# Chunk-parallel normalised recurrence with polar-factor weights and feed-forward residual output

A Trainium2 kernel in raw Bass, and a series of changes to it. Each change is traced through the code, then its result is given.

The kernel cuts each sequence into 16 chunks of 32 steps and advances all 128 chunks together, two steps per move, over 35 moves in three passes. After a prologue that normalises rows and iterates the polar factors, PE multiplies states into PSUM banks, DVE combines them with the `UZ` projections, ScalarE takes squares and roots, and Pool forms the feed-forward sums and the `PV` products. At each pass end the final states move through `EDGE` to become the next chunk's start. A last comparison sets `FLAG`, and further sequential passes run if the edges have not settled. All order across engines comes from explicit semaphore counts such as `wt_ready`, `r_ready`, `w_ready` and `uz_copied`.

## The inputs

The reference program's inputs, by name, type and shape:

~~~text
L0_attn_x: float32 [8, 512, 128]
L0_attn_Wq: float32 [128, 128]
L0_attn_Wv: float32 [128, 128]
L0_attn_Wc: float32 [128, 128]
L0_attn_identity: float32 [128]
L0_attn_W_lh: float32 [128, 128]
L0_attn_W_rh: float32 [128, 128]
L0_ffn_theta: float32 [128, 128]
L0_ffn_phi: float32 [128, 128]
L0_ffn_theta_noise: float32 [128, 128]
L0_ffn_phi_noise: float32 [128, 128]
~~~

## The kernel

This version passes the check below. Parts that the changes do not touch are left out, as marked.

~~~python
from contextlib import ExitStack
import math
import concourse.bass as bass
from concourse import mybir
ALU = mybir.AluOpType
ACT = mybir.ActivationFunctionType
F32 = mybir.dt.float32
BF16 = mybir.dt.bfloat16
I32 = mybir.dt.int32
LN_EPS = 1e-5
RMS_EPS = 1e-6
NORM_EPS = 1e-8
POLAR_ITERS = 12
STEPS = 32
FIRST = 25
GUESS_PASSES = 2
TOL = 2e-5
TWO_PI_A = 6.28125
TWO_PI_B = 0.0019350051879882812
TWO_PI_C = 2.0 * math.pi - TWO_PI_A - TWO_PI_B
ROUND = 12582912.0
SIN_MAX = 3.1415925
LN_ITER = 1
def bass_layer(nc, x, Wq, Wv, Wc, identity, W_lh, W_rh, theta, phi, theta_noise, phi_noise, out):
    B, T, C = x.shape
    P = C
    NCHUNK = T // STEPS
    BANK = 512
    BT = BANK // P
    BATCHES = STEPS // BT
    STORES = (4, 8, 12, 16, 20, 24, 28, 30, 32)
    assert P == 128 and B * NCHUNK == P and FIRST % 2 == 1
    E = P + 1
    PITCH = P + 2
    EPS_COL = math.sqrt(RMS_EPS * C)
    MOVES = [(j, p) for p in range(GUESS_PASSES + 1) for j in range(0 if p else FIRST + 1, STEPS, 2)]
    LAST = len(MOVES)
    GUESSES = LAST - STEPS // 2
    def step_of(s):
        return MOVES[s - 1][0] + 1 if s else FIRST
    def ends_pass(s):
        return s > 0 and step_of(s) == STEPS - 1
    def bounds_before(s):
        return sum(ends_pass(i) for i in range(s))
    CHECK = bounds_before(LAST)
    FIRST_PAIR = FIRST // 2
    PAIRS = [*range(FIRST_PAIR + 1, STEPS // 2), *range(FIRST_PAIR + 1)]
    def uz(j):
        return (j // 2) * 3 + (2 if j % 2 else 0)
    def pair_width(q):
        return 2 if q == FIRST_PAIR else 3
    PAIRS_A = {0: (1, 2, 3), 1: (5, 6), 2: (8, 9)}
    PAIRS_B = {0: (4,), 1: (7,), 2: (10,), 3: (11,), 4: (12,), 5: (13,), 6: (14,), 7: (15,)}
    FFN_A = {m: m - 3 for m in range(3, 3 + STEPS // 2)}
    V_A = {10: 2, 11: 4, 12: 6, 13: 8, 14: 10}
    V_B = {8: 0, 9: 1, 10: 3, 11: 5, 12: 7, 13: 9, 14: 11, 15: 12, 16: 13, 17: 14, 18: 15}
    assert GUESSES == 19
    ctx = ExitStack()
    with ctx:
        def sb(name, shape, dt=F32):
            return ctx.enter_context(nc.sbuf_tensor(name, shape, dt))
        def sem(name):
            return ctx.enter_context(nc.semaphore(name))
        bank = [ctx.enter_context(nc.psum_tensor(f"bank{i}", [P, BANK], F32)) for i in range(8)]
        X = sb("X", [P, STEPS, C])
        XN = sb("XN", [P, STEPS, C])
        XF = sb("XF", [P, STEPS, C])
        OUT = sb("OUT", [P, STEPS, C])
        XNT = sb("XNT", [P, STEPS * P])
        VT = sb("VT", [P, STEPS * P])
        UZ = sb("UZ", [P, STEPS // 2 * 3, PITCH])
        W = sb("W", [P, PITCH])
        WMID = sb("WMID", [P, PITCH])
        WT = [sb(f"WT{i}", [P, P]) for i in range(2)]
        WTM = [sb(f"WTM{i}", [P, P]) for i in range(2)]
        EDGE = [sb(f"EDGE{i}", [P, B, NCHUNK]) for i in range(2)]
        DIAG = sb("DIAG", [P, P])
        SQE = sb("SQE", [P, PITCH])
        SQM = sb("SQM", [P, PITCH])
        SSE = sb("SSE", [P, 2])
        SSM = sb("SSM", [P, 1])
        RT = sb("RT", [P, STEPS])
        RINV = sb("RINV", [P, STEPS])
        EINV = sb("EINV", [P, 1])
        EINV2 = sb("EINV2", [P, 1])
        REND = sb("REND", [P, 1])
        RSTART = sb("RSTART", [P, 1])
        SHIFTED = sb("SHIFTED", [P, P])
        E0COL = sb("E0COL", [P, 1])
        PV = sb("PV", [P, 4, P])
        DIFF = sb("DIFF", [P, P])
# ... lines 92 to 94 left out
        SAMES = sb("SAMES", [1, P])
        SAME = sb("SAME", [1, 1])
        FLAG = sb("FLAG", [1, 2], I32)
        STATS = sb("STATS", [P, STEPS, 6])
        MV = sb("MV", [P, STEPS, 2])
        SD = sb("SD", [P, STEPS])
        RSTD = sb("RSTD", [P, STEPS])
        SHIFT = sb("SHIFT", [P, STEPS])
        WQ = sb("WQ", [P, P])
        WV = sb("WV", [P, P])
        WC = sb("WC", [P, P])
        WVT = sb("WVT", [P, P])
        WCT = sb("WCT", [P, P])
        MNT = sb("MNT", [P, 2, P])
        M = sb("M", [P, P])
        O2T = sb("O2T", [P, P])
        OL = sb("OL", [P, P])
        WP = [sb(f"WP{m}", [P, P]) for m in range(2)]
        PX = [sb(f"PX{m}", [P, P]) for m in range(2)]
        PXT = [[sb(f"PXT{m}_{par}", [P, P]) for m in range(2)] for par in range(2)]
        PP = [sb(f"PP{m}", [P, P]) for m in range(2)]
        SSW = sb("SSW", [P, 2])
        NRM = sb("NRM", [P, 2])
        NRE = sb("NRE", [P, 2])
        NRI = sb("NRI", [P, 2])
        ROOT_OF_ONE = sb("ROOT_OF_ONE", [P, 2])
        H0 = sb("H0", [P, 1])
        IDENT = sb("IDENT", [P, P])
        IDENT15 = sb("IDENT15", [P, P])
        ONES = sb("ONES", [P, P])
        ONES16 = sb("ONES16", [P, P], BF16)
        EPS_LN = sb("EPS_LN", [P, 1])
        ANG = sb("ANG", [P, 2, P])
        NOISE = sb("NOISE", [P, 2, P])
        TURN = sb("TURN", [P, 2, P])
        CS = sb("CS", [P, 2 * P])
        FSQ = sb("FSQ", [P, 2, 2, 2 * P])
        FS = sb("FS", [P, 2, 2, P])
        FR = sb("FR", [P, 2, 2, P])
# ... lines 134 to 147 left out
        S = {n: sem(n) for n in names}
# ... lines 149 to 157 left out
        OT = PXT[POLAR_ITERS % 2]
        GRAM, NEXT, NEXTT, PRE = bank[0:2], bank[2:4], bank[4:6], bank[6:8]
        YB, PB, TB, FILL = bank[0:4]
        FB, PJ = bank[4:6], bank[6:8]
        OUT_BANKS, TM = bank[4:7], bank[7]
        def split(ap):
            return ap.rearrange("p (b k) -> p b k", b=B)
        def edge_new(buf):
            return buf[:, :, 1:NCHUNK]
        def edge(buf):
            return buf[:, :, :].rearrange("p b k -> p (b k)")
        def ends(ap):
            return split(ap)[:, :, 0:NCHUNK - 1]
        def tile(j):
            return slice(j * P, (j + 1) * P)
        def state(s):
            return W if s else UZ[:, uz(FIRST), :]
        def stationary(s):
            return edge(EDGE[bounds_before(s) % 2]) if ends_pass(s) else WT[s % 2][:, :]
        def norm_of(s):
            return RSTART[:, 0:1] if ends_pass(s) else RT[:, step_of(s):step_of(s) + 1]
        block = ctx.enter_context(nc.Block())
        @block.sync
        def _(sp):
# ... lines 182 to 187 left out
            for first, last in zip((0, *STORES), STORES):
                sp.wait_ge(S["out_done"], last)
                sp.dma_start(out_view[:, first:last, :], OUT[:, first:last, :]).then_inc(S["stored"], 16)
            sp.wait_ge(S["stored"], 16 * len(STORES))
            sp.wait_ge(S["flag_ready"], 1)
            more = sp.value_load(FLAG[0:1, 0:1], min_val=0, max_val=1)
            with sp.If(more > 0):
                sp.wait_ge(S["redo_out"], (NCHUNK - 1) * STEPS)
                sp.dma_start(out_view, OUT[:, :, :]).then_inc(S["stored"], 16)
                sp.wait_ge(S["stored"], 16 * (len(STORES) + 1))
            sp.end_ifs()
        def further_passes(eng, starts, one_step):
            eng.wait_ge(S["flag_ready"], 1)
            more = eng.value_load(FLAG[0:1, 0:1], min_val=0, max_val=1)
            with eng.If(more > 0):
                starts()
                with eng.Fori(1, NCHUNK) as p:
                    for j in range(STEPS):
                        one_step(p, j)
            eng.end_ifs()
        def redone(p, j):
            return p * STEPS + (j - STEPS)
        @block.gpsimd
        def _(pool):
            pool.memset(IDENT[:, :], 0.0).then_inc(S["ident_ready"], 1)
            pool.wait_ge(S["ident_ready"], 1)
            pool.affine_select(out=IDENT[:, :], in_=IDENT[:, :], compare_op=ALU.not_equal, fill=1.0, base=0,
                               pattern=[[-1, P]], channel_multiplier=1).then_inc(S["ident_ready"], 1)
            for src, dst in ((theta, ANG[:, 0, :]), (phi, ANG[:, 1, :]),
                             (theta_noise, NOISE[:, 0, :]), (phi_noise, NOISE[:, 1, :])):
                pool.dma_start(dst, src).then_inc(S["ang_loaded"], 16)
            pool.dma_start(H0[:, :], identity.rearrange("(c a) -> c a", a=1)).then_inc(S["h0_loaded"], 16)
            for b in range(BATCHES):
                pool.wait_ge(S["rstd_done"], b + 1)
                for t in (b * BT, b * BT + 3):
                    pool.tensor_scalar(XN[:, t, :], X[:, t, :], MV[:, t, 0:1], RSTD[:, t:t + 1],
                                       ALU.subtract, ALU.mult).then_inc(S["xn_pool"], 1)
            def end_scaled(e):
                pool.wait_ge(einv_ready, e + 1)
                pool.tensor_scalar(DIAG[:, :], IDENT[:, :], EINV[:, 0:1], None, ALU.mult).then_inc(diag_ready, 1)
            def ffn_sum(f):
                pool.wait_ge(S["ffn_sq"], f + 1)
                if f >= 2:
                    pool.wait_ge(S["ffn_root"], f - 1)
                pool.tensor_tensor(FS[:, f % 2, :, :], FSQ[:, f % 2, :, 0:P], FSQ[:, f % 2, :, P:2 * P],
                                   ALU.add).then_inc(S["ffn_sum"], 1)
            def ffn_added(f):
                pool.wait_ge(S["ffn_root"], f + 1)
                pool.tensor_tensor(XF[:, 2 * f:2 * f + 2, :], X[:, 2 * f:2 * f + 2, :], FR[:, f % 2, :, :],
                                   ALU.add).then_inc(S["xf_done"], 1)
            end_scaled(0)
            for f in range(STEPS // 2):
                if f == FFN_A[GUESSES - 1]:
                    end_scaled(1)
                ffn_sum(f)
                if f:
                    ffn_added(f - 1)
            ffn_added(STEPS // 2 - 1)
            pool.wait_ge(wt_ready, GUESSES + 1)
            pool.tensor_tensor(SIZE2[:, :], edge(EDGE[(CHECK + 1) % 2]), edge(EDGE[(CHECK + 1) % 2]),
                               ALU.mult).then_inc(S["size2_done"], 1)
            pool.wait_ge(S["v_copied"], BATCHES)
            for j in range(STEPS):
                m = GUESSES + j // 2
                if j % 2:
                    pool.wait_ge(wt_ready, m + 2)
                    wt = WT[(m + 1) % 2]
                else:
                    pool.wait_ge(wtm_ready, j // 2 + 1)
                    wt = WTM[m % 2]
                if j >= 4:
                    pool.wait_ge(S["y_done"], j - 3)
                pool.tensor_tensor(PV[:, j % 4, :], VT[:, tile(j)], wt[:, :], ALU.mult).then_inc(S["pv_done"], 1)
            def again(p, j):
                pool.wait_ge(S["redo_wt"], redone(p, j) + 1)
                pool.tensor_tensor(PV[:, 0, :], VT[:, tile(j)], WT[0][:, :], ALU.mult).then_inc(S["redo_pv"], 1)
            further_passes(pool, lambda: None, again)
        @block.scalar
        def _(act):
            act.dma_start(WP[1][:, :], W_rh).then_inc(S["wp_loaded"], 16)
            act.wait_ge(S["ones_ready"], 1)
            act.activation(ROOT_OF_ONE[:, 0:1], ONES[:, 0:1], ACT.Sqrt)
            act.wait_ge(S["polar_tot"], 1)
            act.activation(NRM[:, :], PRE[0][:, 0:2], ACT.Sqrt).then_inc(S["polar_nrm"], 1)
            def rows_normalised(b, k):
                if 0 <= b < BATCHES:
                    act.wait_ge(S["shift_done"], b + 1)
                    t = b * BT + k
                    act.activation(XN[:, t, :], X[:, t, :], ACT.Identity, bias=SHIFT[:, t:t + 1],
                                   scale=RSTD[:, t:t + 1]).then_inc(S["xn_act"], 1)
            def xt_copied(b):
                act.wait_ge(S["xt_done"], b + 1)
                act.copy(XNT[:, b * BANK:(b + 1) * BANK], PRE[b % 2][:, :]).then_inc(S["xt_copied"], 1)
# ... lines 281 to 311 left out
            xt_copied(BATCHES - 1)
            def root_of_state(s):
                act.wait_ge(ss_ready, s + 1)
                if not ends_pass(s) or s == LAST:
                    j = step_of(s)
                    act.activation(RT[:, j:j + 1], SSE[:, s % 2:s % 2 + 1], ACT.Sqrt,
                                   scale=1.0 / C).then_inc(r_ready, 1)
                    return
                e = bounds_before(s)
                act.wait_ge(einv_ready, e + 1)
                act.activation(REND[:, :], SSE[:, s % 2:s % 2 + 1], ACT.Sqrt,
                               scale=EINV2[:, 0:1]).then_inc(rend_ready, 1)
                act.wait_ge(S["e0_placed"], 1)
                act.wait_ge(shifted, e + 1)
                act.activation(RSTART[:, :], FILL[:, P:P + 1], ACT.Identity,
                               bias=E0COL[:, 0:1]).then_inc(r_ready, 1)
            def norm_of_state(s):
                if s == 0:
                    act.wait_ge(S["u_first_copied"], 1)
                else:
                    act.wait_ge(w_ready, s)
                act.activation(SQE[:, 0:E], state(s)[:, 0:E], ACT.Square,
                               accum_out=SSE[:, s % 2:s % 2 + 1]).then_inc(ss_ready, 1)
                root_of_state(s)
            def pair_copied(i):
                q = PAIRS[i]
                n = pair_width(q)
                act.wait_ge(S["uz_done"], i + 1)
                act.copy(UZ[:, uz(2 * q):uz(2 * q) + n, 0:P],
                         PJ[i % 2][:, 0:n * P].rearrange("p (a c) -> p a c", a=n)).then_inc(S["uz_copied"], 1)
            def v_copied(b):
                act.wait_ge(S["v_done"], 2 * b + 2)
                act.copy(VT[:, b * BANK:(b + 1) * BANK], PJ[b % 2][:, :]).then_inc(S["v_copied"], 1)
            def ffn_squared(f):
                act.wait_ge(S["ffn_done"], f + 1)
                if f >= 2:
                    act.wait_ge(S["ffn_sum"], f - 1)
                act.activation(FSQ[:, f % 2, :, :], FB[f % 2][:, :].rearrange("p (a c) -> p a c", a=2),
                               ACT.Square).then_inc(S["ffn_sq"], 1)
            def ffn_root(f):
                act.wait_ge(S["ffn_sum"], f + 1)
                if f >= 2:
                    act.wait_ge(S["xf_done"], f - 1)
                act.activation(FR[:, f % 2, :, :], FS[:, f % 2, :, :], ACT.Sqrt).then_inc(S["ffn_root"], 1)
            norm_of_state(0)
            pair_copied(0)
            for m in range(LAST):
# ... lines 359 to 361 left out
                else:
                    act.wait_ge(mid_ready, m + 1)
                    act.activation(SQM[:, 0:E], WMID[:, 0:E], ACT.Square, accum_out=SSM[:, 0:1]).then_inc(ssm_ready, 1)
                    act.wait_ge(ssm_ready, m + 1)
                act.activation(RT[:, j:j + 1], SSM[:, 0:1], ACT.Sqrt, scale=1.0 / C).then_inc(rm_ready, 1)
                norm_of_state(m + 1)
                for i in (*PAIRS_A.get(m, ()), *PAIRS_B.get(m, ())):
# ... lines 369 to 376 left out
            def again(p, j):
                act.wait_ge(S["redo_w"], redone(p, j) + 1)
                act.activation(SQE[:, 0:E], W[:, 0:E], ACT.Square, accum_out=SSE[:, 0:1]).then_inc(S["redo_ss"], 1)
                act.wait_ge(S["redo_ss"], redone(p, j) + 1)
                act.activation(RT[:, j:j + 1], SSE[:, 0:1], ACT.Sqrt, scale=1.0 / C).then_inc(S["redo_r"], 1)
            further_passes(act, lambda: None, again)
        @block.vector
        def _(dve):
# ... lines 385 to 388 left out
            for b in (YB, PB):
                dve.memset(b[:, P:E], 0.0).then_inc(S["eps_ready"], 1)
            dve.memset(UZ[:, :, P:E], EPS_COL).then_inc(S["eps_ready"], 1)
            for i in range(2):
                dve.memset(EDGE[i][:, :, 0:1], 0.0).then_inc(S["edge_init"], 1)
            dve.wait_ge(S["ident_ready"], 2)
            dve.tensor_scalar(IDENT15[:, :], IDENT[:, :], 1.5, None, ALU.mult).then_inc(S["id15_ready"], 1)
            dve.wait_ge(S["wp_loaded"], 2 * 16)
            for m in range(2):
# ... lines 398 to 400 left out
            dve.wait_ge(S["polar_nrm"], 1)
            dve.tensor_scalar(NRE[:, :], NRM[:, :], NORM_EPS, None, ALU.add).then_inc(S["polar_nre"], 1)
            dve.wait_ge(S["polar_nre"], 1)
            dve.reciprocal(NRI[:, :], NRE[:, :]).then_inc(S["polar_inv"], 1)
            dve.wait_ge(S["polar_inv"], 1)
            dve.wait_ge(S["wp_transposed"], 1)
            for m in range(2):
                dve.tensor_scalar(PX[m][:, :], WP[m][:, :], NRI[:, m:m + 1], None,
                                  ALU.mult).then_inc(S["px_copied"], 1)
            for m in range(2):
                dve.tensor_scalar(PXT[0][m][:, :], PRE[1][:, m * P:(m + 1) * P], NRI[:, m:m + 1], None,
                                  ALU.mult).then_inc(pxt_copied[m], 1)
            def angles_sum():
                dve.wait_ge(S["ang_loaded"], 4 * 16)
                dve.tensor_tensor(ANG[:, :, :], ANG[:, :, :], NOISE[:, :, :], ALU.add).then_inc(S["ang_sum"], 1)
            def angles_shifted():
                dve.wait_ge(S["ang_sum"], 1)
                dve.tensor_scalar(ANG[:, 0, :], ANG[:, 0, :], math.pi / 2, None, ALU.add).then_inc(S["ang_sum"], 1)
            def turns():
                dve.wait_ge(S["ang_sum"], 2)
                dve.tensor_scalar(TURN[:, :, :], ANG[:, :, :], 0.5 / math.pi, ROUND, ALU.mult,
                                  ALU.add).then_inc(S["turn_a"], 1)
            def turns_rounded():
                dve.wait_ge(S["turn_a"], 1)
                dve.tensor_scalar(TURN[:, :, :], TURN[:, :, :], ROUND, None, ALU.subtract).then_inc(S["turn_b"], 1)
            def turns_off(n, part):
                dve.wait_ge(S["turn_b"], 1)
                if n:
                    dve.wait_ge(S["turn_c"], n)
                dve.scalar_tensor_tensor(out=ANG[:, :, :], in0=TURN[:, :, :], scalar=-part, in1=ANG[:, :, :],
                                         op0=ALU.mult, op1=ALU.add).then_inc(S["turn_c"], 1)
            def angles_clipped():
                dve.wait_ge(S["turn_c"], 3)
                dve.tensor_scalar(ANG[:, :, :], ANG[:, :, :], SIN_MAX, -SIN_MAX, ALU.min,
                                  ALU.max).then_inc(S["turn_d"], 1)
            def place_h0():
                dve.wait_ge(S["h0_loaded"], 16)
                dve.wait_ge(S["edge_init"], 2)
                for i in range(2):
                    dve.tensor_scalar(EDGE[i][:, :, 0:1], EDGE[i][:, :, 0:1], H0[:, 0:1], None,
                                      ALU.add).then_inc(S["h0_placed"], 1)
            def place_shift():
                dve.memset(SHIFTED[:, :], 0.0).then_inc(S["shift_placed"], 1)
                dve.wait_ge(S["shift_placed"], 1)
                dve.tensor_copy(split(SHIFTED[:, :])[:, :, 1:NCHUNK],
                                ends(IDENT[:, :])).then_inc(S["shift_placed"], 1)
            def place_e0():
                dve.tensor_reduce(E0COL[:, :], split(IDENT[:, :])[:, :, 0], mybir.AxisListType.X,
                                  ALU.add).then_inc(S["e0_placed"], 1)
            def weights_transposed():
                dve.wait_ge(S["w_transposed"], 1)
                dve.tensor_copy(WVT[:, :], PRE[1][:, 2 * P:3 * P]).then_inc(S["wt_copied"], 1)
                dve.tensor_copy(WCT[:, :], PRE[1][:, 3 * P:4 * P]).then_inc(S["wt_copied"], 1)
            def row_stats(b):
                if 0 <= b < BATCHES:
                    dve.wait_ge(x_loaded[b], 16)
                    for t in range(b * BT, (b + 1) * BT):
                        dve.bn_stats(STATS[:, t, :], X[:, t, :]).then_inc(S["stats_done"], 1)
            def row_mean_var(b):
                if 0 <= b < BATCHES:
                    for t in range(b * BT, (b + 1) * BT):
                        dve.wait_ge(S["stats_done"], t + 1)
                        dve.bn_aggr(MV[:, t, :], STATS[:, t, :]).then_inc(S["mv_done"], 1)
            def row_rstd(b):
                if 0 <= b < BATCHES:
                    dve.wait_ge(S["sd_done"], b + 1)
                    dve.reciprocal(RSTD[:, b * BT:(b + 1) * BT],
                                   SD[:, b * BT:(b + 1) * BT]).then_inc(S["rstd_done"], 1)
            def rows_normalised(b):
                if 0 <= b < BATCHES:
                    dve.wait_ge(S["rstd_done"], b + 1)
                    t = b * BT + 1
                    dve.scalar_tensor_tensor(out=SHIFT[:, t:t + 2], in0=MV[:, t:t + 2, 0], scalar=-1.0,
                                             in1=RSTD[:, t:t + 2], op0=ALU.mult,
                                             op1=ALU.mult).then_inc(S["shift_done"], 1)
            dve.wait_ge(S["id15_ready"], 1)
            for it in range(POLAR_ITERS):
                for m in range(2):
                    dve.wait_ge(S["gram_done"], it * 2 + m + 1)
                    dve.scalar_tensor_tensor(out=PP[m][:, :], in0=GRAM[m][:, 0:P], scalar=-0.5,
                                             in1=IDENT15[:, :], op0=ALU.mult, op1=ALU.add).then_inc(S["pp_done"], 1)
                    if it and m == 0 or it == POLAR_ITERS - 1:
                        dve.wait_ge(S["px_transposed"], it * 2 - 1 + m)
# ... lines 484 to 516 left out
            dve.wait_ge(S["nt_done"], 1)
            dve.tensor_copy(MNT[:, 1, :], GRAM[1][:, 0:P]).then_inc(S["nt_copied"], 1)
            def transposed(s):
                dve.wait_ge(t_done, s + 1)
                if ends_pass(s):
                    dve.wait_ge(S["h0_placed"], 2)
                    dve.tensor_copy(edge_new(EDGE[bounds_before(s) % 2]), ends(TB[:, 0:P])).then_inc(wt_ready, 1)
                else:
                    if s >= GUESSES + 3:
                        dve.wait_ge(S["pv_done"], step_of(s) - 3)
                    dve.tensor_copy(WT[s % 2][:, :], TB[:, 0:P]).then_inc(wt_ready, 1)
            def end_prepared(s):
                j = step_of(s)
                dve.wait_ge(r_ready, s + 1)
                dve.reciprocal(EINV[:, :], RT[:, j:j + 1])
                dve.reciprocal(EINV2[:, :], SSE[:, s % 2:s % 2 + 1]).then_inc(einv_ready, 1)
            def mid(m, j):
                dve.wait_ge(S["eps_ready"], 3)
                dve.wait_ge(S["uz_copied"], min(m, len(PAIRS) - 1) + 1)
                dve.wait_ge(r_ready, m + 1)
                dve.wait_ge(y1_done, m + 1)
                dve.scalar_tensor_tensor(out=WMID[:, 0:E], in0=UZ[:, uz(j), 0:E], scalar=norm_of(m),
                                         in1=YB[:, 0:E], op0=ALU.mult, op1=ALU.add).then_inc(mid_ready, 1)
            def mid_norm(m):
                dve.wait_ge(mid_ready, m + 1)
                dve.tensor_tensor_reduce(out=SQM[:, 0:E], in0=WMID[:, 0:E], in1=WMID[:, 0:E], scale=1.0,
                                         scalar=0.0, op0=ALU.mult, op1=ALU.add,
                                         accum_out=SSM[:, 0:1]).then_inc(ssm_ready, 1)
            def second(m, j):
                dve.wait_ge(y2_done, m + 1)
                dve.scalar_tensor_tensor(out=PB[:, 0:P], in0=UZ[:, uz(j) + 1, 0:P], scalar=norm_of(m),
                                         in1=PB[:, 0:P], op0=ALU.mult, op1=ALU.add).then_inc(pre_ready, 1)
            def end(m, j):
                dve.wait_ge(pre_ready, m + 1)
                dve.wait_ge(rm_ready, m + 1)
                dve.scalar_tensor_tensor(out=W[:, 0:E], in0=UZ[:, uz(j + 1), 0:E], scalar=RT[:, j:j + 1],
                                         in1=PB[:, 0:E], op0=ALU.mult, op1=ALU.add).then_inc(w_ready, 1)
            def mid_transposed(m, j):
                dve.wait_ge(tm_done, j // 2 + 1)
                if j >= 4:
                    dve.wait_ge(S["pv_done"], j - 3)
                dve.tensor_copy(WTM[m % 2][:, :], TM[:, 0:P]).then_inc(wtm_ready, 1)
            def inverses(m, j):
                dve.wait_ge(rm_ready, m + 1)
                dve.wait_ge(r_ready, m + 2)
                dve.reciprocal(RINV[:, j:j + 2], RT[:, j:j + 2]).then_inc(S["rinv_done"], 1)
            def written(j):
                dve.wait_ge(S["xf_done"], j // 2 + 1)
                dve.wait_ge(S["rinv_done"], j // 2 + 1)
                dve.wait_ge(S["y_done"], j + 1)
                dve.scalar_tensor_tensor(out=OUT[:, j, :], in0=OUT_BANKS[j % 3][:, 0:P], scalar=RINV[:, j:j + 1],
                                         in1=XF[:, j, :], op0=ALU.mult, op1=ALU.add).then_inc(S["out_done"], 1)
            transposed(0)
            for m in range(GUESSES):
                j = MOVES[m][0]
                mid(m, j)
                mid_norm(m)
                second(m, j)
                if ends_pass(m + 1):
                    end_prepared(m)
                end(m, j)
                transposed(m + 1)
            for m in range(GUESSES, LAST):
                j = MOVES[m][0]
                mid(m, j)
                second(m, j)
                mid_transposed(m, j)
                end(m, j)
                if j:
                    written(j - 1)
                if m + 1 < LAST:
                    transposed(m + 1)
                else:
                    dve.wait_ge(t_done, LAST + 1)
                    dve.wait_ge(S["pv_done"], STEPS - 4)
                    dve.tensor_copy(WT[LAST % 2][:, :], TB[:, 0:P]).then_inc(wt_ready, 1)
                    dve.wait_ge(S["rinv_done"], STEPS // 2 - 1)
                    dve.tensor_scalar(DIAG[:, :], IDENT[:, :], RINV[:, STEPS - 3:STEPS - 2], None,
                                      ALU.mult).then_inc(diag_ready, 1)
                inverses(m, j)
                written(j)
            written(STEPS - 1)
            dve.wait_ge(t_done, LAST + 2)
            dve.tensor_copy(edge_new(EDGE[CHECK % 2]), ends(TB[:, 0:P])).then_inc(S["edges"], 1)
            dve.wait_ge(S["edges"], 1)
            dve.tensor_tensor(DIFF[:, :], edge(EDGE[CHECK % 2]), edge(EDGE[(CHECK + 1) % 2]),
                              ALU.subtract).then_inc(S["diff_done"], 1)
            dve.wait_ge(S["diff_done"], 1)
            dve.tensor_tensor(DIFF2[:, :], DIFF[:, :], DIFF[:, :], ALU.mult).then_inc(S["diff2_done"], 1)
            dve.wait_ge(S["same_tot"], 1)
            dve.tensor_scalar(SAMES[:, :], YB[0:1, 0:P], 0.0, None, ALU.is_le, ALU.add,
                              accum_out=SAME[:, :]).then_inc(S["same_row"], 1)
            dve.wait_ge(S["same_row"], 1)
            dve.tensor_scalar(FLAG[:, 0:1], SAME[:, :], P - 0.5, None, ALU.is_lt).then_inc(S["flag_ready"], 1)
            dve.wait_ge(S["stored"], 16 * len(STORES))
            def end_normalised(n):
                j = STEPS - 1
                dve.tensor_scalar(DIAG[:, :], IDENT[:, :], RINV[:, j:j + 1], None, ALU.mult).then_inc(S["redo_diag"], 1)
                dve.wait_ge(S["redo_end"], n)
                dve.tensor_copy(edge_new(EDGE[CHECK % 2]), ends(TB[:, 0:P])).then_inc(S["edges"], 1)
            def starts():
                dve.wait_ge(S["rinv_done"], STEPS // 2)
                end_normalised(1)
            def again(p, j):
                dve.wait_ge(S["redo_y"], redone(p, j) + 1)
                dve.scalar_tensor_tensor(out=W[:, 0:E], in0=UZ[:, uz(j), 0:E],
                                         scalar=RT[:, j - 1:j] if j else ONES[:, 0:1],
                                         in1=YB[:, 0:E], op0=ALU.mult, op1=ALU.add).then_inc(S["redo_w"], 1)
                dve.wait_ge(S["redo_t"], redone(p, j) + 1)
                dve.tensor_copy(WT[0][:, :], TB[:, 0:P]).then_inc(S["redo_wt"], 1)
                dve.wait_ge(S["redo_r"], redone(p, j) + 1)
                dve.reciprocal(RINV[:, j:j + 1], RT[:, j:j + 1]).then_inc(S["redo_rinv"], 1)
                dve.wait_ge(S["redo_yo"], redone(p, j) + 1)
                dve.wait_ge(S["redo_rinv"], redone(p, j) + 1)
                dve.scalar_tensor_tensor(out=OUT[:, j, :], in0=OUT_BANKS[0][:, 0:P], scalar=RINV[:, j:j + 1],
                                         in1=XF[:, j, :], op0=ALU.mult, op1=ALU.add).then_inc(S["redo_out"], 1)
                if j == STEPS - 1:
                    end_normalised(p + 1)
            further_passes(dve, starts, again)
        @block.tensor
        def _(pe):
            def keep_warm(n):
                for _ in range(n):
                    pe.matmul(bank[4][:, 0:P], ONES[:, :], ONES[:, :], start=True, stop=True)
            def fill(n):
                for _ in range(n):
                    pe.matmul(FILL[:, 0:P], ONES16[:, :], ONES16[:, :], start=True, stop=True)
# ... lines 644 to 665 left out
            for it in range(POLAR_ITERS):
# ... lines 667 to 670 left out
                if it:
                    for m in range(2):
                        pe.transpose(NEXTT[m][:, 0:P], PX[m][:, :], IDENT[:, :]).then_inc(S["px_transposed"], 1)
                if it == 1:
                    pe.wait_ge(S["w_loaded"], 3 * 16)
# ... lines 676 to 705 left out
            def transposed(s):
                if s == 0:
                    pe.wait_ge(S["u_first_copied"], 1)
                    pe.wait_ge(S["o2_copied"], 1)
                else:
                    pe.wait_ge(w_ready, s)
                if ends_pass(s) and s < LAST:
                    e = bounds_before(s)
                    pe.wait_ge(diag_ready, e + 1)
                    pe.matmul(TB[:, 0:P], W[:, 0:P], DIAG[:, :], start=True, stop=True).then_inc(t_done, 1)
                    pe.wait_ge(S["shift_placed"], 2)
                    pe.wait_ge(rend_ready, e + 1)
                    pe.matmul(FILL[:, P:P + 1], SHIFTED[:, :], REND[:, :], start=True, stop=True).then_inc(shifted, 1)
                else:
                    pe.transpose(TB[:, 0:P], state(s)[:, 0:P], IDENT[:, :]).then_inc(t_done, 1)
            def pair(i):
                q = PAIRS[i]
                if i < 2:
                    pe.wait_ge(S["xt_copied"], BATCHES - 1 + i)
                else:
                    pe.wait_ge(S["uz_copied"], i - 1)
                pe.wait_ge(S["nt_copied"], 1)
                b = PJ[i % 2]
                last = pe.matmul(b[:, 0:2 * P], XNT[:, tile(2 * q)], MNT[:, :, :].rearrange("p a c -> p (a c)"),
                                 start=True, stop=True)
                if q != FIRST_PAIR:
                    last = pe.matmul(b[:, 2 * P:3 * P], XNT[:, tile(2 * q + 1)], MNT[:, 0, :], start=True, stop=True)
                last.then_inc(S["uz_done"], 1)
            def ffn(f):
                if f == 0:
                    pe.wait_ge(S["cs_done"], 1)
                if f >= 2:
                    pe.wait_ge(S["ffn_sq"], f - 1)
                for i in range(2):
                    last = pe.matmul(FB[f % 2][:, i * 2 * P:(i + 1) * 2 * P], XNT[:, tile(2 * f + i)], CS[:, :],
                                     start=True, stop=True)
                last.then_inc(S["ffn_done"], 1)
            def values(i):
                b, half = divmod(i, 2)
                if i == 0:
                    pe.wait_ge(S["uz_copied"], len(PAIRS))
                if half == 0 and b >= 2:
                    pe.wait_ge(S["v_copied"], b - 1)
                pe.matmul(PJ[b % 2][:, half * 2 * P:(half + 1) * 2 * P], WVT[:, :],
                          XNT[:, b * BANK + half * 2 * P:b * BANK + (half + 1) * 2 * P],
                          start=True, stop=True).then_inc(S["v_done"], 1)
            def projected(j):
                if j == 0:
                    pe.wait_ge(S["ffn_sq"], STEPS // 2)
                    pe.wait_ge(S["v_copied"], BATCHES)
                if j >= 3:
                    pe.wait_ge(S["out_done"], j - 2)
                pe.wait_ge(S["pv_done"], j + 1)
                pe.matmul(OUT_BANKS[j % 3][:, 0:P], PV[:, j % 4, :], WCT[:, :], start=True,
                          stop=True).then_inc(S["y_done"], 1)
            transposed(0)
            pair(0)
            for m in range(LAST):
                j = MOVES[m][0]
                pe.wait_ge(wt_ready, m + 1)
                pe.matmul(YB[:, 0:P], stationary(m), OT[0][:, :], start=True, stop=True).then_inc(y1_done, 1)
                pe.matmul(PB[:, 0:P], stationary(m), O2T[:, :], start=True, stop=True).then_inc(y2_done, 1)
                for i in PAIRS_A.get(m, ()):
                    pair(i)
                if m in FFN_A:
                    ffn(FFN_A[m])
                if m in V_A:
                    values(V_A[m])
                if m >= GUESSES:
                    if j:
                        projected(j - 1)
                        fill(3)
                    else:
                        pe.wait_ge(S["v_copied"], BATCHES)
                    pe.wait_ge(mid_ready, m + 1)
                    pe.transpose(TM[:, 0:P], WMID[:, 0:P], IDENT[:, :]).then_inc(tm_done, 1)
                    fill(3)
                transposed(m + 1)
                for i in PAIRS_B.get(m, ()):
                    pair(i)
                if m in V_B:
                    values(V_B[m])
                if m >= GUESSES:
                    projected(j)
                    fill(4)
            projected(STEPS - 1)
            pe.wait_ge(wt_ready, LAST + 1)
            pe.wait_ge(diag_ready, CHECK + 1)
            pe.matmul(TB[:, 0:P], W[:, 0:P], DIAG[:, :], start=True, stop=True).then_inc(t_done, 1)
            pe.wait_ge(S["size2_done"], 1)
            pe.wait_ge(S["tol_ready"], 1)
            pe.matmul(YB[0:1, 0:P], MINUS_TOL2[:, :], SIZE2[:, :], start=True, stop=False)
            pe.wait_ge(S["diff2_done"], 1)
            pe.matmul(YB[0:1, 0:P], ONES[:, 0:1], DIFF2[:, :], start=False, stop=True).then_inc(S["same_tot"], 1)
            def end_normalised(n):
                pe.wait_ge(S["redo_diag"], n)
                pe.matmul(TB[:, 0:P], W[:, 0:P], DIAG[:, :], start=True, stop=True).then_inc(S["redo_end"], 1)
            def again(p, j):
                if j == 0:
                    pe.wait_ge(S["edges"], p + 1)
                else:
                    pe.wait_ge(S["redo_out"], redone(p, j))
                pe.matmul(YB[:, 0:P], WT[0][:, :] if j else edge(EDGE[CHECK % 2]), OT[0][:, :],
                          start=True, stop=True).then_inc(S["redo_y"], 1)
                pe.wait_ge(S["redo_w"], redone(p, j) + 1)
                pe.transpose(TB[:, 0:P], W[:, 0:P], IDENT[:, :]).then_inc(S["redo_t"], 1)
                pe.wait_ge(S["redo_pv"], redone(p, j) + 1)
                pe.matmul(OUT_BANKS[0][:, 0:P], PV[:, 0, :], WCT[:, :], start=True, stop=True).then_inc(S["redo_yo"], 1)
                if j == STEPS - 1:
                    end_normalised(p + 1)
            further_passes(pe, lambda: end_normalised(1), again)
_INS = ['L0_attn_x', 'L0_attn_Wq', 'L0_attn_Wv', 'L0_attn_Wc', 'L0_attn_identity', 'L0_attn_W_lh', 'L0_attn_W_rh',
        'L0_ffn_theta', 'L0_ffn_phi', 'L0_ffn_theta_noise', 'L0_ffn_phi_noise']
_OUTS = [((8, 512, 128), 'float32')]
def kernel(**inputs):
# ... lines 821 to 826 left out
    for name in _INS:
        a = _np.ascontiguousarray(inputs[name])
        arrays[f"in_{name}_dram"] = a
        args.append(nc.dram_tensor(f"in_{name}_dram", a.shape, _mybir.dt.from_np(a.dtype), kind="ExternalInput").ap())
    for i, (shape, dtype) in enumerate(_OUTS):
        dt = _mybir.dt.from_np(_np.dtype(dtype))
        args.append(nc.dram_tensor(f"out_{i}_dram", shape, dt, kind="ExternalOutput").ap())
# ... lines 834 to 837 left out
~~~

## The check

Each version is built for the chip and then run in the instruction-level simulator with its race detector on. The run must end, and the outputs must be finite and agree with the reference within bounds. A version can fail by a data race (a PSUM bank conflict among them), a semaphore race, a deadlock, NaN or inf, wrong values, a read of memory that it has not written, or a refusal by the build. The simulator fills memory that was never written with NaN and refuses most reads of bytes that still belong to an earlier tile.

## Change 1, to the kernel above

~~~diff
--- before.py
+++ after.py
@@ -49,11 +49,12 @@
         return (j // 2) * 3 + (2 if j % 2 else 0)
     def pair_width(q):
         return 2 if q == FIRST_PAIR else 3
-    PAIRS_A = {0: (1, 2, 3), 1: (5, 6), 2: (8, 9)}
-    PAIRS_B = {0: (4,), 1: (7,), 2: (10,), 3: (11,), 4: (12,), 5: (13,), 6: (14,), 7: (15,)}
+    PAIRS_A = {0: (1, 2), 1: (4, 5), 2: (7, 8)}
+    PAIRS_B = {0: (3,), 1: (6,), 2: (9,), 3: (10,), 4: (11,), 5: (12,), 6: (13,), 7: (14,), 8: (15,)}
+    PAIR_BANK = [6, 7, 5, 6, 7, 5, 6, 7, 5, 6, 7, 6, 7, 6, 7, 6]
     FFN_A = {m: m - 3 for m in range(3, 3 + STEPS // 2)}
-    V_A = {10: 2, 11: 4, 12: 6, 13: 8, 14: 10}
-    V_B = {8: 0, 9: 1, 10: 3, 11: 5, 12: 7, 13: 9, 14: 11, 15: 12, 16: 13, 17: 14, 18: 15}
+    V_A = {m: 2 * m - 19 for m in range(10, 16)}
+    V_B = {9: 0, **{m: 2 * m - 18 for m in range(10, 16)}, 16: 13, 17: 14, 18: 15}
     assert GUESSES == 19
     ctx = ExitStack()
     with ctx:
@@ -222,9 +223,6 @@
                 for t in (b * BT, b * BT + 3):
                     pool.tensor_scalar(XN[:, t, :], X[:, t, :], MV[:, t, 0:1], RSTD[:, t:t + 1],
                                        ALU.subtract, ALU.mult).then_inc(S["xn_pool"], 1)
-            def end_scaled(e):
-                pool.wait_ge(einv_ready, e + 1)
-                pool.tensor_scalar(DIAG[:, :], IDENT[:, :], EINV[:, 0:1], None, ALU.mult).then_inc(diag_ready, 1)
             def ffn_sum(f):
                 pool.wait_ge(S["ffn_sq"], f + 1)
                 if f >= 2:
@@ -235,10 +233,7 @@
                 pool.wait_ge(S["ffn_root"], f + 1)
                 pool.tensor_tensor(XF[:, 2 * f:2 * f + 2, :], X[:, 2 * f:2 * f + 2, :], FR[:, f % 2, :, :],
                                    ALU.add).then_inc(S["xf_done"], 1)
-            end_scaled(0)
             for f in range(STEPS // 2):
-                if f == FFN_A[GUESSES - 1]:
-                    end_scaled(1)
                 ffn_sum(f)
                 if f:
                     ffn_added(f - 1)
@@ -318,7 +313,7 @@
                                    scale=1.0 / C).then_inc(r_ready, 1)
                     return
                 e = bounds_before(s)
-                act.wait_ge(einv_ready, e + 1)
+                act.wait_ge(einv_ready, 2 * e + 2)
                 act.activation(REND[:, :], SSE[:, s % 2:s % 2 + 1], ACT.Sqrt,
                                scale=EINV2[:, 0:1]).then_inc(rend_ready, 1)
                 act.wait_ge(S["e0_placed"], 1)
@@ -338,7 +333,7 @@
                 n = pair_width(q)
                 act.wait_ge(S["uz_done"], i + 1)
                 act.copy(UZ[:, uz(2 * q):uz(2 * q) + n, 0:P],
-                         PJ[i % 2][:, 0:n * P].rearrange("p (a c) -> p a c", a=n)).then_inc(S["uz_copied"], 1)
+                         bank[PAIR_BANK[i]][:, 0:n * P].rearrange("p (a c) -> p a c", a=n)).then_inc(S["uz_copied"], 1)
             def v_copied(b):
                 act.wait_ge(S["v_done"], 2 * b + 2)
                 act.copy(VT[:, b * BANK:(b + 1) * BANK], PJ[b % 2][:, :]).then_inc(S["v_copied"], 1)
@@ -526,13 +521,17 @@
                         dve.wait_ge(S["pv_done"], step_of(s) - 3)
                     dve.tensor_copy(WT[s % 2][:, :], TB[:, 0:P]).then_inc(wt_ready, 1)
             def end_prepared(s):
-                j = step_of(s)
+                j, e = step_of(s), bounds_before(s)
                 dve.wait_ge(r_ready, s + 1)
-                dve.reciprocal(EINV[:, :], RT[:, j:j + 1])
+                dve.reciprocal(EINV[:, :], RT[:, j:j + 1]).then_inc(einv_ready, 1)
                 dve.reciprocal(EINV2[:, :], SSE[:, s % 2:s % 2 + 1]).then_inc(einv_ready, 1)
+                dve.wait_ge(einv_ready, 2 * e + 1)
+                dve.tensor_scalar(DIAG[:, :], IDENT[:, :], EINV[:, 0:1], None, ALU.mult).then_inc(diag_ready, 1)
             def mid(m, j):
-                dve.wait_ge(S["eps_ready"], 3)
-                dve.wait_ge(S["uz_copied"], min(m, len(PAIRS) - 1) + 1)
+                if m == 0:
+                    dve.wait_ge(S["eps_ready"], 3)
+                if m < len(PAIRS):
+                    dve.wait_ge(S["uz_copied"], m + 1)
                 dve.wait_ge(r_ready, m + 1)
                 dve.wait_ge(y1_done, m + 1)
                 dve.scalar_tensor_tensor(out=WMID[:, 0:E], in0=UZ[:, uz(j), 0:E], scalar=norm_of(m),
@@ -569,11 +568,11 @@
             transposed(0)
             for m in range(GUESSES):
                 j = MOVES[m][0]
+                if ends_pass(m + 1):
+                    end_prepared(m)
                 mid(m, j)
                 mid_norm(m)
                 second(m, j)
-                if ends_pass(m + 1):
-                    end_prepared(m)
                 end(m, j)
                 transposed(m + 1)
             for m in range(GUESSES, LAST):
@@ -722,10 +721,11 @@
                 q = PAIRS[i]
                 if i < 2:
                     pe.wait_ge(S["xt_copied"], BATCHES - 1 + i)
-                else:
-                    pe.wait_ge(S["uz_copied"], i - 1)
-                pe.wait_ge(S["nt_copied"], 1)
-                b = PJ[i % 2]
+                if PAIR_BANK[i] in PAIR_BANK[:i]:
+                    pe.wait_ge(S["uz_copied"], max(k for k in range(i) if PAIR_BANK[k] == PAIR_BANK[i]) + 1)
+                if i == 0:
+                    pe.wait_ge(S["nt_copied"], 1)
+                b = bank[PAIR_BANK[i]]
                 last = pe.matmul(b[:, 0:2 * P], XNT[:, tile(2 * q)], MNT[:, :, :].rearrange("p a c -> p (a c)"),
                                  start=True, stop=True)
                 if q != FIRST_PAIR:
@@ -734,6 +734,8 @@
             def ffn(f):
                 if f == 0:
                     pe.wait_ge(S["cs_done"], 1)
+                if f == 1:
+                    pe.wait_ge(S["uz_copied"], max(k for k in range(len(PAIRS)) if PAIR_BANK[k] == 5) + 1)
                 if f >= 2:
                     pe.wait_ge(S["ffn_sq"], f - 1)
                 for i in range(2):
@@ -774,12 +776,12 @@
                 if m >= GUESSES:
                     if j:
                         projected(j - 1)
-                        fill(3)
+                        fill(2)
                     else:
                         pe.wait_ge(S["v_copied"], BATCHES)
                     pe.wait_ge(mid_ready, m + 1)
                     pe.transpose(TM[:, 0:P], WMID[:, 0:P], IDENT[:, :]).then_inc(tm_done, 1)
-                    fill(3)
+                    fill(6)
                 transposed(m + 1)
                 for i in PAIRS_B.get(m, ()):
                     pair(i)
@@ -787,7 +789,7 @@
                     values(V_B[m])
                 if m >= GUESSES:
                     projected(j)
-                    fill(4)
+                    fill(2)
             projected(STEPS - 1)
             pe.wait_ge(wt_ready, LAST + 1)
             pe.wait_ge(diag_ready, CHECK + 1)
~~~

The change rotates the pair projections over three banks through `PAIR_BANK`, reschedules pairs and values, moves the `DIAG` scaling from Pool to `end_prepared`, and alters waits and `fill` counts. Two things are to be checked: whether bank 5 is drained of one user's data before `pair` or `ffn` writes it again, and whether the new `einv_ready` counts order `EINV`, `EINV2` and `DIAG` before their readers.

`PAIR_BANK` gives bank 5 to pairs 2, 5 and 8. Before pair 2, PE has waited for `wt_ready` 1 and, in `pair(1)`, for `xt_copied` 8, so the prologue work of DVE and ScalarE on that bank is past. Pair 5 waits for `uz_copied` 3 and pair 8 for 6, the copies of pairs 2 and 5. `ffn(1)`, the first user of `FB[1]`, waits for 9, the copy of pair 8. That copy belongs to ScalarE's move 2 and `ffn(1)` to PE's move 4, so bank 5 is drained before each new user and no circle forms.

`end_prepared` runs in moves 2 and 18, with e = 0 and 1. Each call raises `einv_ready` to 2e + 1 after `EINV` and to 2e + 2 after `EINV2`. DVE's product waits for 2e + 1 before it reads `EINV`; ScalarE waits for 2e + 2 before it reads `EINV2`.

`diag_ready` thus reaches 1 and 2 for PE's boundary matmuls, and 3 after the write from `RINV`. DVE's copies wait for `t_done` 4 and 20 before `DIAG` is rewritten.

Verdict: it passes the check.

Result: the version passed the check.

## Change 2, on top of change 1

~~~diff
--- before.py
+++ after.py
@@ -237,10 +237,6 @@
                 ffn_sum(f)
                 if f:
                     ffn_added(f - 1)
-            ffn_added(STEPS // 2 - 1)
-            pool.wait_ge(wt_ready, GUESSES + 1)
-            pool.tensor_tensor(SIZE2[:, :], edge(EDGE[(CHECK + 1) % 2]), edge(EDGE[(CHECK + 1) % 2]),
-                               ALU.mult).then_inc(S["size2_done"], 1)
             pool.wait_ge(S["v_copied"], BATCHES)
             for j in range(STEPS):
                 m = GUESSES + j // 2
@@ -253,6 +249,11 @@
                 if j >= 4:
                     pool.wait_ge(S["y_done"], j - 3)
                 pool.tensor_tensor(PV[:, j % 4, :], VT[:, tile(j)], wt[:, :], ALU.mult).then_inc(S["pv_done"], 1)
+                if j == 1:
+                    ffn_added(STEPS // 2 - 1)
+                if j == 3:
+                    pool.tensor_tensor(SIZE2[:, :], edge(EDGE[(CHECK + 1) % 2]), edge(EDGE[(CHECK + 1) % 2]),
+                                       ALU.mult).then_inc(S["size2_done"], 1)
             def again(p, j):
                 pool.wait_ge(S["redo_wt"], redone(p, j) + 1)
                 pool.tensor_tensor(PV[:, 0, :], VT[:, tile(j)], WT[0][:, :], ALU.mult).then_inc(S["redo_pv"], 1)
~~~

The change places Pool's final `ffn_added` after step 1 of the `PV` loop and the `SIZE2` product after step 3, dropping the separate `wt_ready` wait. Two things are to be checked: whether `written` gets the last `xf_done` increment without the `PV` loop depending on that same `written`, and whether the loop's own `wt_ready` waits cover the `EDGE` buffer that `SIZE2` reads.

`ffn_added(15)` brings `xf_done` to 16, and `written(30)` and `written(31)` wait for that count. On Pool the call now follows `PV` steps 0 and 1, which need `v_copied` 8, `wtm_ready` 1 and `wt_ready` 21. The last two come from DVE's `mid_transposed(19, 0)` and `transposed(20)`. Both stand before `written(0)` in move 19, and of `xf_done` `written(0)` itself needs only 1.

The `y_done` waits, through which `PV` depends on `projected` and hence on `out_done`, start at step 4, behind the moved call. Its own wait, `ffn_root` 16, needs `ffn_sum` 16 and `xf_done` 14, and both are reached inside the loop over `f`. So the sixteenth increment needs no `written` call, and the last two receive it.

Step 3 has m = 20 and waits for `wt_ready` >= 22. `SIZE2` reads `EDGE[(CHECK + 1) % 2]`, which is `EDGE[1]` for `CHECK` = 2. Its copy is DVE's `transposed(19)`, increment 20, so 22 covers it. The later edge copy targets `EDGE[0]`, and PE reads `SIZE2` behind `size2_done`.

Verdict: it passes the check.

Result: the version passed the check.

## Change 3, on top of change 2

~~~diff
--- before.py
+++ after.py
@@ -735,8 +735,6 @@
             def ffn(f):
                 if f == 0:
                     pe.wait_ge(S["cs_done"], 1)
-                if f == 1:
-                    pe.wait_ge(S["uz_copied"], max(k for k in range(len(PAIRS)) if PAIR_BANK[k] == 5) + 1)
                 if f >= 2:
                     pe.wait_ge(S["ffn_sq"], f - 1)
                 for i in range(2):
@@ -777,7 +775,7 @@
                 if m >= GUESSES:
                     if j:
                         projected(j - 1)
-                        fill(2)
+                        fill(3)
                     else:
                         pe.wait_ge(S["v_copied"], BATCHES)
                     pe.wait_ge(mid_ready, m + 1)
~~~

The change removes the `uz_copied` wait from `ffn(1)` and raises the `fill` count after `projected(j - 1)` from 2 to 3. Two things are to be checked: whether ScalarE's last `pair_copied` read of bank 5 is complete before `ffn(1)` writes that bank, and whether the added `fill` matmul writes `FILL` only where no other engine accesses that bank at that time.

Pair 8 is the last pair in bank 5, and `PAIRS_A` places it in move 2, so its copy is in the list that ScalarE walks after `norm_of_state(3)`. In move 3 ScalarE issues the root from `SSM` that raises `rm_ready` to 4. The Trainium skill's PSUM page calls ScalarE's queue strict FIFO and says that an increment on an engine instruction fires when it completes, so `rm_ready` 4 comes after the copy of pair 8.

DVE's `end(3, j)` waits for `rm_ready` 4 and raises `w_ready` to 4. PE's `transposed(4)`, in move 3, waits for `w_ready` 4. `ffn(1)` belongs to move 4, behind it on PE, so bank 5 has been read before it is written.

The raised `fill` stands under `if j:`, in moves 20 to 34, and writes bank 3. ScalarE reads `FILL` for `RSTART` at states 3 and 19, the second read raising `r_ready` to 20. DVE's `mid` of move 19 waits for that count, and PE waits for `mid_ready` 20 before leaving move 19. Both reads are over before the added matmul.

Verdict: it passes the check.

Result: the version passed the check.
